# A change to a kernel

A Trainium2 kernel in raw Bass. Each change is traced through the code before it is run; then its result is given, and at the end why.

## The inputs

From the reference program:

~~~python
kernel_name = 'mk_flamingo_gated_d4_seqx_r8_d970b9'
~~~

The reference program's inputs, by name, type and shape:

~~~text
x: float32 [4, 256, 256]
ctx_512: float32 [4, 256, 64]
g_xattn: float32 [4]
g_ffn: float32 [4]
L0_xattn_Wq: float32 [64, 64]
L0_xattn_Wk: float32 [64, 64]
L0_xattn_gamma_raw: float32 []
L0_ffn_gate_w: float32 [16, 256]
L0_ffn_w13: float32 [16, 352, 256]
L0_ffn_w2: float32 [16, 256, 176]
L0_ffn_sw13: float32 [704, 256]
L0_ffn_sw2: float32 [256, 352]
L1_xattn_Wq: float32 [2048, 256]
L1_xattn_w_kc_q: float32 [16, 128, 192]
L1_xattn_w_kc_kv: float32 [16, 128, 64]
L1_xattn_W_qr: float32 [16, 192, 64]
L1_xattn_W_kr: float32 [16, 64, 64]
L1_xattn_Wo: float32 [256, 2048]
L1_ffn_w1: float32 [704, 256]
L1_ffn_w2: float32 [704, 256]
L1_ffn_w3: float32 [256, 704]
L2_xattn_Wc: float32 [256, 256]
L2_xattn_bc: float32 [256]
L2_ffn_W_base: float32 [256, 256]
L2_ffn_b_base: float32 [256]
L2_ffn_W_router: float32 [8, 256]
L2_ffn_A_w: float32 [8, 8, 256]
L2_ffn_B_w: float32 [8, 256, 8]
L3_xattn_Wq: float32 [256, 256]
L3_xattn_Wkv_expand: float32 [512, 64]
L3_xattn_Wout: float32 [256, 256]
L3_ffn_Wr: float32 [256, 8]
L3_ffn_br: float32 [8]
L3_ffn_Wd: float32 [8, 256, 16]
L3_ffn_bd: float32 [8, 16]
L3_ffn_Wu: float32 [8, 16, 256]
L3_ffn_bu: float32 [8, 256]
~~~

## The kernel

This version passes the check below. Parts that the changes do not touch are left out, as marked.

~~~python
from contextlib import ExitStack
import concourse.bass as bass
from concourse import mybir
F32 = mybir.dt.float32
BF16 = mybir.dt.bfloat16
ACT = mybir.ActivationFunctionType
ALU = mybir.AluOpType
AX = mybir.AxisListType.X
P = 128
NB = 4
S = 256
D = 256
TILES = NB * S // P
NH = 16
# ... lines 15 to 27 left out
KEY_HEADS = {"grouped": 4, "causal": NH}
ROWS = 6 * 16
ALL_ROWS = ROWS + 3
PHASES = ["moe", "latent", "ternary", "grouped", "lora", "causal", "adapter"]
ATTENTIONS = ("latent", "grouped", "causal")
FILLS = {
    "moe": {0: 7, 1: 6, 2: 7, 3: 6, 4: 7, 5: 6, 6: 1, 7: 3},
    "ternary": {0: 2, 1: 2, 2: 2, 6: 1, 7: 1},
    "lora": {0: 1, 1: 1, 6: 1, 7: 1},
    "adapter": {0: 1, 1: 1, 6: 1, 7: 1},
}
def front(phase, b):
    if phase == "latent":
        return [(i % 2, "q", b, i) for i in range(NH // 2)]
# ... lines 42 to 48 stand in the diff
        return [(h % 2, "s", b, h) for h in (2 * n, 2 * n + 1)] if b < NB and 0 <= n < NH // 2 else []
    order = front(phase, 0)
    for hp in range(NH // 2 + 1):
        if stacked:
            order += scores(0, hp - 1)
            if hp < NH // 2:
                order += stacks(phase, 0, hp)
        else:
            order += scores(0, hp)
    order += [(7, "turn", 0, 0), (7, "max", 0, 0)]
    if stacked:
        order += front(phase, 1)
    for b in range(NB):
        ahead = b + 1 < NB
        if ahead and not stacked:
# ... lines 64 to 70 stand in the diff
                order.append((6, "o", b, hp - 1 if phase == "latent" else hp // 2 - 1))
            if not stacked:
# ... lines 73 to 87 stand in the diff
    banks[7].append("first")
    for phase in PHASES:
        if phase in ATTENTIONS:
            for bank, what, b, k in attention_fills(phase):
                banks[bank].append((phase, what, b, k))
        else:
# ... lines 94 to 102 left out
def fill(phase, bank, b, k):
    return fills_before(phase, bank) + b * FILLS[phase][bank] + k + 1
def fill_at(phase, what, b, k=0):
    for bank, keys in BANK_FILLS.items():
        if (phase, what, b, k) in keys:
            return bank, keys.index((phase, what, b, k)) + 1
    raise KeyError((phase, what, b, k))
def build(nc, a, out):
    with ExitStack() as ctx:
# ... lines 112 to 115 left out
        PS = ctx.enter_context(nc.psum_tensor("PS", [P, 8, 512], F32))
# ... lines 117 to 126 left out
        identb = sb("identb", [P, P], BF16)
        ones = sb("ones", [P, P])
# ... lines 129 to 176 left out
        for slot in range(2):
            cut = areas(arena, slot * 4352)
            fold_w.append([cut(P, 4, D), cut(96, 2, 4, P), cut(DC, 4, 192), cut(DC, 4, DC),
# ... lines 180 to 183 left out
        probs = cut(P, 2, 2, 512)
# ... lines 185 to 191 left out
        OTN, OTR = cut(P, 4, S), cut(P, 4, S)
# ... lines 193 to 217 left out
        KS = [half(cut, ALL_ROWS, NH, S) for _ in range(2)]
# ... lines 219 to 239 left out
        maskT = sb("maskT", [P, P], BF16)
# ... lines 241 to 253 left out
        filled = [sem(f"bank_filled{k}") for k in range(8)]
        drained = [sem(f"bank_drained{k}") for k in range(8)]
# ... lines 256 to 266 left out
        g_step = sem("g_step")
# ... lines 268 to 274 left out
        mv_ready, rstd_ready, xn_ready = sem("mv_ready"), sem("rstd_ready"), sem("xn_ready")
# ... lines 276 to 279 left out
        parts_ready, ones_set = sem("parts_ready"), sem("ones_set")
# ... lines 281 to 284 left out
        norm_ready = sem("norm_ready")
# ... lines 286 to 295 left out
        def _(sp):
            xv = a["x"].rearrange("(t p) d -> p t d", p=P)
            sp.dma_start(ctxT[0:DC, :], a["ctxT"]).then_inc(first_loaded, 16)
            sp.dma_start(wqk0[:, :, :], a["wqk0"]).then_inc(first_loaded, 16)
            sp.dma_start(ident[:, :], a["ident"]).then_inc(first_loaded, 16)
            sp.dma_start(gates[:, :], a["gates"]).then_inc(first_loaded, 16)
            sp.dma_start(X[:, :, :], xv).then_inc(first_loaded, 16)
            def fold_group(n):
                for dst, name in zip(fold_w[n % 2], ("wq1", "wkq1T", "wqr1T", "wkr1T", "wkv1", "wo1T")):
                    sp.dma_start(dst, a[name][n]).then_inc(fold_loaded[n % 2], 16)
            fold_group(0)
            fold_group(1)
            sp.dma_start(W_r[:, :, :], a["w_r0"]).then_inc(expert_loaded, 16)
            sp.dma_start(sel_e[:, :], a["sel_e"]).then_inc(expert_loaded, 16)
            sp.dma_start(W_g[:, :, :], a["w_g0"]).then_inc(expert_loaded, 16)
            sp.dma_start(W_u[:, :, :], a["w_u0"]).then_inc(expert_loaded, 16)
            for n in range(2, FG):
                sp.wait_ge(fold_filled, 4 * (n - 2) + 4)
                fold_group(n)
            sp.dma_start(ctxN[:, :, :], a["ctx"].rearrange("(t p) d -> p t d", p=P)).then_inc(rope_loaded, 16)
            sp.dma_start(ctxNs[:, :, :], a["ctx_swapped"].rearrange("(t p) d -> p t d", p=P)) \
                .then_inc(rope_loaded, 16)
            sp.dma_start(ropeN[:, :, :, :], a["ropeN"]).then_inc(rope_loaded, 16)
            sp.dma_start(ropeT[:, :, :], a["ropeT"]).then_inc(rope_loaded, 16)
            sp.dma_start(w12[:, :, :], a["w12"]).then_inc(mlp_loaded, 16)
            full = H1 // P
            sp.dma_start(w3[:, 0:full, :], a["w3T"][0:full * P, :].rearrange("(c p) d -> p c d", p=P)) \
                .then_inc(mlp_loaded, 16)
            sp.dma_start(w3[0:H1 - full * P, full, :], a["w3T"][full * P:H1, :]).then_inc(mlp_loaded, 16)
            sp.wait_ge(graph_added, NB)
            full = F0 // P
            sp.dma_start(W_d[:, 0:full, :], a["w_d0"][0:full * P, :].rearrange("(c p) d -> p c d", p=P)) \
                .then_inc(down_loaded, 16)
            sp.dma_start(W_d[0:F0 - full * P, full, :], a["w_d0"][full * P:F0, :]).then_inc(down_loaded, 16)
            sp.wait_ge(filled[6], fill("moe", 6, NB - 1, 0))
            sp.dma_start(ctxTs, a["ctxT_swapped"]).then_inc(rope_loaded, 16)
            for dst, name in ((stack, "stack"), (wv_2, "sel_v2"), (wo_2, "wo_2"),
# ... lines 333 to 336 left out
                              (maskT[:, :], "maskT")):
                sp.dma_start(dst, a[name]).then_inc(late_loaded, 16)
            def place_max(phase):
                for b in range(NB):
                    if phase == "latent":
                        bank, value = fill_at(phase, "max", b)
                        sp.wait_ge(drained[bank], value)
                        sp.dma_start(qT1[b % 2][DC:DC + 1, :, :], NMT).then_inc(max_placed, 16)
                        continue
                    sp.wait_ge(max_split, b + 1 + (NB if phase == "causal" else 0))
                    for part in range(3):
# ... lines 348 to 353 stand in the diff
            for b in range(NB):
                sp.wait_ge(drained[6], fill("adapter", 6, b, 0))
                sp.dma_start(ov[:, 2 * b:2 * b + 2, :], X[:, 2 * b:2 * b + 2, :]).then_inc(stored, 16)
            sp.wait_ge(stored, 16 * NB)
        LATE = 16 * 18
        @block.gpsimd
        def _(pool):
# ... lines 361 to 368 left out
            def graph(b, p, nb):
# ... lines 370 to 373 left out
            def prepare(phase):
                def body(b, p, nb):
# ... lines 376 to 381 left out
            def rotate(b):
                p = b % 2
                if b >= 2:
                    bank, value = fill_at("latent", "y", b - 2)
# ... lines 386 to 410 left out
            for k, (w, c) in enumerate(((w12[:, 0:2, :], 0), (w12[:, 2:4, :], 1), (w3[:, 0:5, :], 2),
# ... lines 412 to 415 left out
                pool.tensor_scalar(less[0:parts, 0:n], wf, thr[0:parts, 1, c:c + 1], None, ALU.is_lt) \
                    .then_inc(ternary_ready, 1)
                pool.tensor_scalar(wf, wf, thr[0:parts, 0, c:c + 1], None, ALU.is_gt) \
                    .then_inc(ternary_ready, 1)
                pool.wait_ge(ternary_ready, 3 * k + 2)
                pool.tensor_tensor(wf, wf, less[0:parts, 0:n], ALU.subtract).then_inc(ternary_ready, 1)
                pool.wait_ge(ternary_ready, 3 * k + 3)
            pairs(pool, prepare("ternary"))
            for b in range(NB):
                rstd(pre_no("grouped", b) + BASE)
            pairs(pool, prepare("lora"))
            for b in range(NB):
                rstd(pre_no("causal", b) + BASE)
            for b in range(NB - 1):
                rstd(pre_no("adapter", b) + BASE)
        @block.scalar
        def _(act):
            act.wait_ge(first_loaded, 16 * N_FIRST)
            act.activation(TG[:, 0:8], gates[:, 0:8], ACT.Tanh)
            act.activation(TG[:, 8:9], gates[:, 8:9], ACT.Tanh, scale=0.5).then_inc(gates_ready, 1)
            act.activation(identb[:, :], ident[:, :], ACT.Copy).then_inc(ident_ready, 1)
# ... lines 437 to 441 left out
            for b in range(NB):
# ... lines 443 to 446 left out
                act.activation(sim[p], src, ACT.Copy, scale=0.0625)
                act.activation(sg[p], src, ACT.Tanh, scale=0.03125).then_inc(sim_scaled, 1)
# ... lines 449 to 466 left out
            def moe(b, p, nb):
                act.wait_ge(nmax_ready, b + 1)
                for i in range(2):
                    last = act.activation(EX[:, i, :], PS[:, 7, i * E0:(i + 1) * E0], ACT.Exp,
                                          bias=NMAX[:, i:i + 1], accum_out=Z[:, i:i + 1])
                last.then_inc(drained[7], 1)
                for c in range(PAIRS0):
                    g = c % 2
                    act.wait_ge(filled[g], fill("moe", g, b, c // 2))
                    if c >= 2:
                        act.wait_ge(drained[g], fill("moe", g, b, c // 2 - 1))
                    else:
                        act.wait_ge(drained[g], fill("moe", g, b, -1))
                    if c == PAIRS0 - 1:
                        act.activation(tanh_g[0:F0 % P, g, 0:S], PS[0:F0 % P, g, 0:S], ACT.Tanh, scale=0.5) \
                            .then_inc(tanh_ready, 1)
                    else:
                        act.activation(tanh_g[:, g, :], PS[:, g, :], ACT.Tanh, scale=0.5) \
                            .then_inc(tanh_ready, 1)
                    if c == 1:
                        act.wait_ge(filled[7], fill("moe", 7, b, 1))
                        act.activation(CT[p][:, :], PS[0:3 * PART, 7, 0:P].bitcast(BF16), ACT.Copy) \
                            .then_inc(drained[7], 1)
                xt_out(fill("moe", 7, b, 2), 1 - p)
            pairs(act, moe)
            def evacuate(phase, what, b, k, *copies):
                bank, value = fill_at(phase, what, b, k)
# ... lines 494 to 501 left out
            def turned_and_max(phase, b, turn_first):
                if turn_first:
                    xt_out(fill_at(phase, "turn", b)[1], (b + 1) % 2)
                evacuate(phase, "max", b, 0, (NMT, PS[0:NH, 7, 0:S]))
                if not turn_first:
                    xt_out(fill_at(phase, "turn", b)[1], (b + 1) % 2)
            latent_queries(0)
            turned_and_max("latent", 0, True)
            for b in range(NB):
                if b < NB - 1:
                    latent_queries(b + 1)
                for hp in range(NH // 2):
                    s = hp % 2
                    bank, value = fill_at("latent", "st", b, hp)
                    act.wait_ge(filled[bank], value)
                    if hp >= 2:
                        act.wait_ge(filled[6], fill_at("latent", "o", b, hp - 2)[1])
                    act.activation(probs[:, s, :, :], PS[:, bank:bank + 2, :], ACT.Exp).then_inc(drained[bank], 1)
                if b < NB - 1:
                    turned_and_max("latent", b + 1, False)
            def ternary(b, p, nb):
                for k in range(CH1):
                    m = min(P, H1 - k * P)
                    act.wait_ge(filled[k % 3], fill("ternary", k % 3, b, k // 3))
                    if k >= 2:
                        act.wait_ge(drained[(k - 2) % 3], fill("ternary", (k - 2) % 3, b, (k - 2) // 3))
                    else:
                        act.wait_ge(drained[(k + 1) % 3], fill("ternary", (k + 1) % 3, b, -1))
                    act.activation(tanh_g[0:m, k % 2, 0:S], PS[0:m, k % 3, 0:S], ACT.Tanh, scale=0.5) \
                        .then_inc(tanh1_ready, 1)
                xt_out(fill("ternary", 7, b, 0), 1 - p)
            pairs(act, ternary)
# ... lines 534 to 536 left out
            def stacks_out(phase, b, n):
                for bank, what, _, _ in stacks(phase, b, n):
                    to = QS if what == "qs" else KS
                    evacuate(phase, what, b, n, (to[b % 2][0:ROWS, 2 * n:2 * n + 2, :], PS[0:ROWS, bank, :]
                                                 .rearrange("p (a s) -> p a s", a=2)))
            def attention(phase):
                values_out(phase, 0)
                for n in range(NH // 2):
                    stacks_out(phase, 0, n)
                xt_out(fill_at(phase, "turn", 0)[1], 1)
                values_out(phase, 1)
                n = 512 if phase == "grouped" else 384
                for b in range(NB):
                    ahead = b < NB - 1
# ... lines 551 to 564 stand in the diff
                            evacuate(phase, "o", b, g - 1, (OTR[:, g - 1, :], PS[:, 6, 0:S]))
                    evacuate(phase, "o", b, 3, (OTR[:, 3, :], PS[:, 6, 0:S]))
                    if ahead:
                        xt_out(fill_at(phase, "turn", b + 1)[1], b % 2)
                    if b + 2 < NB:
                        values_out(phase, b + 2)
            attention("grouped")
            def lora(b, p, nb):
                act.wait_ge(nmax_ready, NB + b + 1)
                for i in range(2):
                    last = act.activation(EX[:, i, 0:E2], LG[:, i, 0:E2], ACT.Exp, bias=NMAX[:, i:i + 1])
                last.then_inc(exp_ready, 1)
                act.wait_ge(filled[1], fill("lora", 1, b, 0))
                act.activation(HWT[0:E2 * R2, :], PS[0:E2 * R2, 1, 0:S], ACT.Copy).then_inc(drained[1], 1)
                xt_out(fill("lora", 7, b, 0), 1 - p)
            pairs(act, lora)
            attention("causal")
            def adapter(b, p, nb):
                act.wait_ge(nmax_ready, 2 * NB + b + 1)
                for i in range(2):
                    last = act.activation(EX[:, i, 0:E3], LG[:, i, 0:E3], ACT.Exp, bias=NMAX[:, i:i + 1],
                                          accum_out=Z[:, i:i + 1])
                last.then_inc(exp_ready, 1)
                act.wait_ge(filled[1], fill("adapter", 1, b, 0))
                act.activation(HWT[:, :], PS[:, 1, 0:S], ACT.Copy)
                act.activation(WT[:, :], PS[0:E3, 1, S:2 * S], ACT.Copy).then_inc(drained[1], 1)
                if b < NB - 1:
                    xt_out(fill("adapter", 7, b, 0), 1 - p)
# ... lines 593 to 595 left out
        def _(dve):
# ... lines 597 to 608 left out
            def loop(name, body, count):
                base = v_total[0]
                def one(b, p, nb):
                    start(base + b * count)
                    body(b, p, nb)
# ... lines 614 to 618 left out
            def stats(b):
                link(dve.bn_stats(BN[:, 0, :], X[:, b * 2, :]))
                link(dve.bn_stats(BN[:, 1, :], X[:, b * 2 + 1, :]))
                part()
                dve.bn_aggr(MV[:, 0, :], BN[:, 0, :])
                dve.bn_aggr(MV[:, 1, :], BN[:, 1, :]).then_inc(mv_ready, 1)
# ... lines 625 to 632 left out
            def prepare_stats(phase, b, nb):
                stats(nb)
            def prepare_norm(phase, b, nb):
                normalise(pre_no(phase, b) + NB, nb, fill(phase, 7, b, -1))
            def add_residual(phase, b, k, gate):
                dve.wait_ge(filled[6], fill(phase, 6, b, k))
# ... lines 639 to 641 left out
                dve.wait_ge(drained[6], fill(phase, 6, b, k))
            for dst, value in ((neg_half[:, :], -0.5), (eps[:, :], 1e-5), (ones[:, :], 1.0),
# ... lines 644 to 658 left out
            def graph(b, p, nb):
                stats(b)
# ... lines 661 to 690 left out
            stats(0)
# ... lines 692 to 704 left out
            def moe(b, p, nb):
                dve.wait_ge(filled[7], fill("moe", 7, b, 0))
                dve.tensor_reduce(NMAX[:, :], PS[:, 7, 0:2 * E0].rearrange("p (a e) -> p a e", a=2), AX, ALU.max,
                                  negate=True).then_inc(nmax_ready, 1)
                dve.wait_ge(drained[7], fill("moe", 7, b, 0))
# ... lines 710 to 735 left out
                for c in range(PAIRS0):
# ... lines 737 to 742 left out
                    dve.wait_ge(drained[g], fill("moe", g, b, c // 2))
                    dve.wait_ge(filled[2 + g], fill("moe", 2 + g, b, c // 2))
                    dve.tensor_tensor(hidden[0:m, 0:n], gated[0:m, 0:n], PS[0:m, 2 + g, 0:n], ALU.mult) \
                        .then_inc(drained[2 + g], 1)
                    dve.wait_ge(drained[2 + g], fill("moe", 2 + g, b, c // 2))
                    dve.wait_ge(filled[4 + g], fill("moe", 4 + g, b, c // 2))
# ... lines 749 to 752 left out
                    if c == 8:
                        prepare_stats("moe", b, nb)
                    if c == 10:
                        prepare_norm("moe", b, nb)
# ... lines 757 to 761 left out
            link(dve.tensor_scalar(less[:, 0:3], less[:, 0:3], 1.0 / (H1 * D), 1e-8, ALU.mult, ALU.add))
            link(dve.tensor_scalar(thr[:, 0, :], less[:, 0:3], 0.5, None, ALU.mult))
            dve.tensor_scalar(thr[:, 1, :], less[:, 0:3], -0.5, None, ALU.mult).then_inc(thr_ready, 1)
            v_total[0] += 4
            def sequence():
                start(v_total[0])
# ... lines 768 to 776 stand in the diff
            def output(phase, b, gate):
                bank, value = fill_at(phase, "y", b)
                dve.wait_ge(filled[bank], value)
                xb = X[:, 2 * b:2 * b + 2, :]
                dve.scalar_tensor_tensor(xb, PS[:, bank, :].rearrange("p (a d) -> p a d", a=2), gate, xb,
                                         ALU.mult, ALU.add).then_inc(drained[bank], 1)
                dve.wait_ge(drained[bank], value)
            def maximum(phase, b, h):
                bank, value = fill_at(phase, "s", b, h)
                if h == 0:
                    dve.wait_ge(filled[7], fill_at(phase, "max", b - 1)[1] if b else fills_before(phase, 7))
                dve.wait_ge(filled[bank], value)
                if phase == "causal":
# ... lines 790 to 795 left out
            def divide(b, hp):
                k = hp % 2
                bank, value = fill_at("latent", "o", b, hp)
# ... lines 799 to 805 left out
            prepare_next("latent", 0)
            for h in range(NH):
                maximum("latent", 0, h)
            for b in range(NB):
                for hp in range(NH // 2):
                    if hp:
                        divide(b, hp - 1)
                    if b < NB - 1:
                        maximum("latent", b + 1, 2 * hp)
                        maximum("latent", b + 1, 2 * hp + 1)
                        if hp == 4:
                            prepare_next("latent", b + 1)
# ... lines 818 to 820 left out
            def ternary(b, p, nb):
                dve.wait_ge(filled[6], fill("ternary", 6, b, -1))
                for k in range(CH1):
                    m = min(P, H1 - k * P)
                    dve.wait_ge(tanh1_ready, b * CH1 + k + 1)
                    dve.scalar_tensor_tensor(HD[0:m, k, :], tanh_g[0:m, k % 2, 0:S], 1.0,
                                             PS[0:m, k % 3, S:2 * S], ALU.add, ALU.mult) \
                        .then_inc(drained[k % 3], 1)
                prepare_stats("ternary", b, nb)
                prepare_norm("ternary", b, nb)
# ... lines 831 to 838 stand in the diff
                if bank is None:
                    link(taken)
                else:
                    taken.then_inc(drained[bank], 1)
                    dve.wait_ge(drained[bank], value)
                link(dve.tensor_copy(parts[1], rest_))
                dve.tensor_tensor(parts[2], rest_, parts[1], ALU.subtract).then_inc(ready, 1)
                dve.wait_ge(ready, n)
            def split_operands(phase, b):
                n = 2 * b + (2 * NB if phase == "causal" else 0)
                if phase == "grouped":
                    bank, value = (7, fills_before(phase, 7)) if b == 0 else fill_at(phase, "turn", b - 1)
# ... lines 851 to 855 left out
                for k, (what, parts) in enumerate((("q", QP), ("k", KP))):
                    bank, value = fill_at(phase, what, b)
# ... lines 858 to 860 left out
            def split_max(phase, b):
                bank, value = fill_at(phase, "max", b)
                dve.wait_ge(filled[bank], value)
                split([NM3[:, k, :] for k in range(3)], PS[0:NH, bank, 0:S], RM[:, :], max_split,
                      b + 1 + (NB if phase == "causal" else 0), bank, value)
            def over_denominator(phase, b, g):
                bank, value = fill_at(phase, "den", b, g)
                dve.wait_ge(filled[bank], value)
                dve.reciprocal(RD[:, g % 2, :], PS[:, bank, 0:S]).then_inc(drained[bank], 1)
                dve.wait_ge(drained[bank], value)
                dve.tensor_tensor(OTN[:, g, :], OTR[:, g, :], RD[:, g % 2, :], ALU.mult).then_inc(norm_ready, 1)
            def attention(phase, gate):
                sequence()
                split_operands(phase, 0)
                prepare_next(phase, 0)
# ... lines 876 to 878 left out
                split_operands(phase, 1)
                for b in range(NB):
                    ahead = b < NB - 1
                    for hp in range(NH // 2 + 1):
                        if ahead and hp:
# ... lines 884 to 894 stand in the diff
                    output(phase, b, gate)
                sequence_end()
            attention("grouped", TG[:, 2:3])
            def top_two():
                part()
# ... lines 900 to 902 left out
            def lora(b, p, nb):
                dve.wait_ge(filled[0], fill("lora", 0, b, 0))
# ... lines 905 to 929 left out
                prepare_stats("lora", b, nb)
                prepare_norm("lora", b, nb)
                add_residual("lora", b, 0, TG[:, 6:7])
            loop("lora", lora, 11)
            attention("causal", TG[:, 3:4])
            for b in range(NB):
                start(v_total[0])
                dve.wait_ge(filled[0], fill("adapter", 0, b, 0))
# ... lines 938 to 964 left out
                if b < NB - 1:
                    stats(b + 1)
                    normalise(pre_no("adapter", b) + NB, b + 1, fill("adapter", 7, b, -1))
# ... lines 968 to 970 left out
        def _(pe):
            mm = pe.matmul
# ... lines 973 to 977 left out
            for k in range(2):
                for n in range(2):
                    last = mm(PS[0:DC, 4 + 2 * k + n, :], wqk0[:, k, :], ctxT[0:DC, n * 512:(n + 1) * 512],
# ... lines 981 to 983 left out
            for b in range(NB):
                for i in range(2):
                    last = mm(PS[:, b, i * S:(i + 1) * S], qk0[:, 0, (2 * b + i) * P:(2 * b + i + 1) * P],
# ... lines 987 to 1038 left out
            def free(phase, k, b, n):
                pe.wait_ge(drained[k], fill(phase, k, b, n - 1))
# ... lines 1041 to 1045 left out
            def moe(b, p, nb):
# ... lines 1047 to 1071 left out
                def down(c):
                    k = 4 + c % 2
                    pe.wait_ge(drained[k], fill("moe", k, b, c // 2))
# ... lines 1075 to 1077 left out
                    for f, e, f0, m in chunks(c):
                        for i in range(2):
                            last = mm(PS[:, 6, i * D:(i + 1) * D], H[0:m, c % 2, e, i * P:(i + 1) * P],
                                      W_d[0:m, f, :], start=f == 0 and i == 0, stop=f == CH0 - 1,
                                      skip_group_check=True)
                    last.then_inc(h_used if c < PAIRS0 - 1 else filled[6], 1)
                for c in range(PAIRS0):
                    up(c)
                    if c == 1:
# ... lines 1087 to 1092 left out
                        pe.wait_ge(drained[7], fill("moe", 7, b, 1))
# ... lines 1094 to 1104 left out
            mm(PS[:, 7, 0:4], ones[:, :], absum[:, :], start=True, stop=True).then_inc(abs_summed, 1)
            def begin(phase, what, b, k=0):
                bank, value = fill_at(phase, what, b, k)
                pe.wait_ge(drained[bank], value - 1)
                return bank
# ... lines 1110 to 1120 left out
            def xt_there(phase, b):
                if b == 0:
                    pe.wait_ge(drained[7], fills_before(phase, 7))
                else:
                    pe.wait_ge(drained[7], fill_at(phase, "turn", b - 1)[1])
# ... lines 1126 to 1134 left out
            def latent_scores(b, h):
                if h == 0:
                    pe.wait_ge(kv_ready, b * 4 + 4)
                    for i in (NH // 2 - 2, NH // 2 - 1):
                        bank, value = fill_at("latent", "q", b, i)
                        pe.wait_ge(drained[bank], value)
                bank = begin("latent", "s", b, h)
                for i in range(2):
                    last = mm(PS[:, bank, i * S:(i + 1) * S], qT1[b % 2][0:DC, h, i * P:(i + 1) * P],
                              KR[b % 2][0:DC, :], start=True, stop=True)
                last.then_inc(filled[bank], 1)
            def latent_exponents(b, hp):
                bank = begin("latent", "st", b, hp)
                for e in range(2):
                    for t in range(2):
                        last = mm(PS[:, bank + e, t * S:(t + 1) * S], KR[b % 2][:, t * P:(t + 1) * P],
                                  qT1[b % 2][:, 2 * hp + e, :], start=True, stop=True)
                last.then_inc(filled[bank], 1)
            def latent_values(b, hp):
                s = hp % 2
                bank, value = fill_at("latent", "st", b, hp)
                pe.wait_ge(drained[bank], value)
                bank = begin("latent", "o", b, hp)
                for e in range(2):
                    v0 = DC * (1 - e)
                    for t in range(2):
                        last = mm(PS[:, bank, e * S:(e + 1) * S], VV[b % 2][:, t, v0:v0 + P],
                                  probs[:, s, e, t * S:(t + 1) * S], start=t == 0, stop=t == 1)
# ... lines 1163 to 1168 left out
            for b in range(NB):
                ahead = b < NB - 1
                if ahead:
                    latent_queries(b + 1)
                pe.wait_ge(max_placed, (b + 1) * 16)
                for hp in range(NH // 2 + 1):
# ... lines 1175 to 1178 left out
                    if ahead and hp < NH // 2:
                        latent_scores(b + 1, 2 * hp)
                        latent_scores(b + 1, 2 * hp + 1)
                if ahead:
                    turned_max("latent", b + 1)
                    turned_next("latent", b + 1)
                bank, value = fill_at("latent", "o", b, NH // 2 - 1)
                pe.wait_ge(drained[bank], value)
                bank = begin("latent", "y", b)
                for i in range(2):
                    for hp in range(NH // 2):
                        last = mm(PS[:, bank, i * D:(i + 1) * D], OT1[:, hp, i * P:(i + 1) * P], PM[:, hp, :],
# ... lines 1191 to 1193 left out
            def ternary(b, p, nb):
                free("ternary", 7, b, 0)
                def down(k):
                    m = min(P, H1 - k * P)
                    pe.wait_ge(drained[k % 3], fill("ternary", k % 3, b, k // 3))
                    if k == 0:
                        free("ternary", 6, b, 0)
                    for i in range(2):
                        last = mm(PS[:, 6, i * D:(i + 1) * D], HD[0:m, k, i * P:(i + 1) * P], w3[0:m, k, :],
                                  start=k == 0 and i == 0, stop=k == CH1 - 1, skip_group_check=True)
                    if k == CH1 - 1:
                        last.then_inc(filled[6], 1)
                for k in range(CH1):
                    m = min(P, H1 - k * P)
                    free("ternary", k % 3, b, k // 3)
                    for w in range(2):
                        for c in range(2):
                            last = mm(PS[0:m, k % 3, w * S:(w + 1) * S], w12[:, 2 * w + c, k * P:k * P + m],
# ... lines 1212 to 1215 left out
                prepare("ternary", b)
                down(CH1 - 1)
            pairs(pe, ternary)
            pe.wait_ge(late_loaded, LATE)
            def attention(phase):
                wv, wo = (wv_2, wo_2) if phase == "grouped" else (wv_3, wo_3)
                causal = phase == "causal"
                key_heads = KEY_HEADS[phase]
                def operands(b):
                    context = ctxT[:, b * S:(b + 1) * S]
                    if causal:
                        xt_there(phase, b)
                        bank = begin(phase, "q", b)
                        for g in range(2):
                            for c in range(2):
                                last = mm(PS[:, bank, g * S:(g + 1) * S], wq_3[:, c, g * P:(g + 1) * P],
                                          XT[b % 2][:, c, :], start=c == 0, stop=c == 1)
                        last.then_inc(filled[bank], 1)
                        bank = begin(phase, "k", b)
                        for g in range(2):
                            last = mm(PS[:, bank, g * S:(g + 1) * S], wk_3[:, g * P:(g + 1) * P],
                                      context[0:DC, :], start=True, stop=True)
                        last.then_inc(filled[bank], 1)
                    for t in range(2):
# ... lines 1240 to 1248 stand in the diff
                        parts, rows = (KP, P if causal else DC) if keys else (QP, P)
                        for e in range(2):
                            h = 2 * n + e
                            for k in range(3):
                                last = mm(PS[0:ROWS, bank, e * S:(e + 1) * S], stack[0:rows, 3 * keys + k, h % 8, :],
                                          parts[0:rows, k, h // 8, :], start=k == 0, stop=k == 2)
                        last.then_inc(filled[bank], 1)
                def key_head(h):
                    return h * key_heads // NH
                def there(b, n):
                    for what, m in (("qs", n), ("ks", key_head(2 * n) // 2)):
                        bank, value = fill_at(phase, what, b, m)
                        pe.wait_ge(drained[bank], value)
                def scores(b, h):
                    if h % 2 == 0:
                        there(b, h // 2)
                    bank = begin(phase, "s", b, h)
                    for i in range(2):
                        n = P if causal and i == 0 else S
                        last = mm(PS[:, bank, i * S:i * S + n], QS[b % 2][0:ROWS, h, i * P:(i + 1) * P],
                                  KS[b % 2][0:ROWS, key_head(h), 0:n], start=True, stop=not causal)
                        if causal:
                            last = mm(PS[:, bank, i * S + i * P:i * S + (i + 1) * P], identb[:, :], maskS[:, :],
# ... lines 1272 to 1297 stand in the diff
                            last = mm(PS[32 * j:32 * j + 32, 6, q0:S], VB[b % 2][:, t, h * 32:(h + 1) * 32],
                                      probs[:, s, e, t * S:t * S + S - q0], start=t == 0, stop=t == 1,
                                      skip_group_check=True)
                    last.then_inc(probs_used if s == 0 else filled[6], 1)
                def denominators(b, g):
                    bank, value = fill_at(phase, "o", b, g)
                    pe.wait_ge(drained[bank], value)
                    bank = begin(phase, "den", b, g)
                    mm(PS[:, bank, 0:S], sel_den[:, :], OTR[:, g, :], start=True, stop=True) \
                        .then_inc(filled[bank], 1)
                operands(0)
                for hp in range(NH // 2 + 1):
                    if hp:
# ... lines 1311 to 1317 stand in the diff
                for b in range(NB):
# ... lines 1319 to 1350 stand in the diff
                free("lora", 7, b, 0)
                free("lora", 0, b, 0)
                n = E2 + E2 * R2
                for i in range(2):
                    for c in range(2):
                        last = mm(PS[:, 0, i * n:(i + 1) * n], XT[p][:, c, i * P:(i + 1) * P], ra_2[:, c, :],
# ... lines 1357 to 1359 left out
                for i in range(2):
                    y = PS[:, 6, i * D:(i + 1) * D]
                    for c in range(2):
                        mm(y, XT[p][:, c, i * P:(i + 1) * P], wb_2[:, c, :], start=c == 0 and i == 0, stop=False,
                           skip_group_check=True)
                    mm(y, ones[0:1, :], biasb_2, start=False, stop=False, skip_group_check=True)
                pe.wait_ge(drained[0], fill("lora", 0, b, 0))
# ... lines 1367 to 1371 left out
                pe.wait_ge(drained[1], fill("lora", 1, b, 0))
                for i in range(2):
                    last = mm(PS[:, 6, i * D:(i + 1) * D], HWT[0:E2 * R2, i * P:(i + 1) * P], bt_2,
                              start=False, stop=True, skip_group_check=True)
                last.then_inc(filled[6], 1)
            pairs(pe, lora)
            attention("causal")
            for b in range(NB):
# ... lines 1380 to 1383 left out
                for i in range(2):
                    for c in range(2):
                        mm(PS[:, 0, i * n:(i + 1) * n], XT[p][:, c, i * P:(i + 1) * P], dr_3[:, c, :],
                           start=c == 0, stop=False)
                    last = mm(PS[:, 0, i * n:(i + 1) * n], ones[0:1, :], bdr_3, start=False, stop=True)
                last.then_inc(filled[0], 1)
                pe.wait_ge(drained[0], fill("adapter", 0, b, 0))
# ... lines 1391 to 1397 left out
                pe.wait_ge(drained[1], fill("adapter", 1, b, 0))
                free("adapter", 6, b, 0)
                for i in range(2):
                    y = PS[:, 6, i * D:(i + 1) * D]
                    mm(y, HWT[:, i * P:(i + 1) * P], wu_3, start=True, stop=False)
                    last = mm(y, WT[:, i * P:(i + 1) * P], bu_3, start=False, stop=True)
                last.then_inc(filled[6], 1)
def kernel(**inputs):
    import ml_dtypes
    import numpy as np
    import concourse.bacc as bacc
    from concourse.bass_utils import run_bass_kernel_spmd
    f32 = np.float32
    g = {k: np.asarray(v) for k, v in inputs.items()}
    arrays = {}
    def chunked(w, c=P):
        return w.reshape(w.shape[0] // c, c, w.shape[1]).transpose(1, 0, 2)
    arrays["x"] = g["x"].reshape(NB * S, D)
    ctx = g["ctx_512"].reshape(NB * S, DC)
    swapped = np.concatenate([ctx[:, DC // 2:], ctx[:, :DC // 2]], axis=1)
    arrays["ctx"], arrays["ctxT"] = ctx, ctx.T
    arrays["ctx_swapped"], arrays["ctxT_swapped"] = swapped, swapped.T
    gates = np.concatenate([g["g_xattn"], g["g_ffn"], g["L0_xattn_gamma_raw"].reshape(1)])
    arrays["gates"] = np.broadcast_to(gates, (P, 9))
    arrays["ident"] = np.eye(P, dtype=f32)
    arrays["wqk0"] = np.stack([g["L0_xattn_Wq"].T, g["L0_xattn_Wk"].T], axis=1)
    w13, sw13 = g["L0_ffn_w13"], g["L0_ffn_sw13"]
    arrays["w_g0"] = chunked(np.concatenate([w13[:, :I0].reshape(-1, D), sw13[:2 * I0]]).T)
    arrays["w_u0"] = chunked(np.concatenate([w13[:, I0:].reshape(-1, D), sw13[2 * I0:]]).T)
    arrays["w_d0"] = np.concatenate([g["L0_ffn_w2"].transpose(0, 2, 1).reshape(-1, D), g["L0_ffn_sw2"].T])
    arrays["w_r0"] = chunked(g["L0_ffn_gate_w"].T)
    sel = np.zeros((3, PART, F0), f32)
    for f in range(F0):
        sel[:, min(f // I0, E0), f] = 1.0
    arrays["sel_e"] = sel.reshape(3 * PART, F0).astype(ml_dtypes.bfloat16)
    def groups(w):
        return w.reshape(4, 4, *w.shape[1:])
    arrays["wq1"] = groups(g["L1_xattn_Wq"].reshape(NH, P, D)).transpose(0, 2, 1, 3)
    arrays["wkq1T"] = groups(g["L1_xattn_w_kc_q"]).reshape(4, 4, P, 2, 96).transpose(0, 4, 3, 1, 2)
    arrays["wqr1T"] = groups(g["L1_xattn_W_qr"]).transpose(0, 3, 1, 2)
    arrays["wkr1T"] = groups(g["L1_xattn_W_kr"]).transpose(0, 3, 1, 2)
    arrays["wkv1"] = groups(g["L1_xattn_w_kc_kv"]).transpose(0, 2, 1, 3)
    arrays["wo1T"] = groups(g["L1_xattn_Wo"].T.reshape(NH, P, D)).transpose(0, 2, 1, 3)
    inv = (f32(1.0) / np.power(f32(10000.0), np.arange(0, DC, 2, dtype=f32) / f32(DC))).astype(f32)
    freq = np.arange(S, dtype=f32)[:, None] * inv[None, :]
    cos, sin = np.repeat(np.cos(freq), 2, axis=1), np.repeat(np.sin(freq), 2, axis=1)
    sin = np.concatenate([-sin[:, :DC // 2], sin[:, DC // 2:]], axis=1)
    rope = np.stack([cos, sin])
    arrays["ropeN"] = rope.reshape(2, 2, P, DC).transpose(2, 1, 0, 3)
    arrays["ropeT"] = rope.transpose(2, 0, 1)
    w12 = np.concatenate([chunked(g["L1_ffn_w1"].T), chunked(g["L1_ffn_w2"].T)], axis=1)
    arrays["w12"], arrays["w3T"] = w12, g["L1_ffn_w3"].T
    def slots(rows, cols=0):
        return np.zeros((rows, NH, 32), f32)
# ... lines 1452 to 1456 left out
    arrays["sel_v2"] = v2.reshape(DC + 1, 512)
# ... lines 1458 to 1461 left out
    arrays["wk_3"], arrays["wv_3"] = wkv[:D].T, v3.reshape(DC + 1, 512)
    arrays["wq_3"] = chunked(g["L3_xattn_Wq"].T)
    pairings = ((0, 1, 0, 1, 0, 2), (0, 0, 1, 1, 2, 0))
    stack = np.zeros((8, 16, 6, 8, 6, 16), f32)
    for keys in range(2):
# ... lines 1467 to 1472 stand in the diff
        o[:, :16] = w.T.reshape(NH, 16, D)
        if name == "wo_2":
            o[0, 16] = g["L2_xattn_bc"]
        arrays[name] = chunked(o.reshape(512, D))
    arrays["wb_2"] = chunked(g["L2_ffn_W_base"].T)
    ra = np.concatenate([g["L2_ffn_W_router"], g["L2_ffn_A_w"].reshape(-1, D)]).T
    arrays["ra_2"] = chunked(ra)
    arrays["bt_2"] = g["L2_ffn_B_w"].transpose(0, 2, 1).reshape(E2 * R2, D)
    arrays["biasb_2"] = g["L2_ffn_b_base"].reshape(1, D)
    wd = g["L3_ffn_Wd"].transpose(1, 0, 2).reshape(D, E3 * R3)
    arrays["dr_3"] = chunked(np.concatenate([wd, g["L3_ffn_Wr"]], axis=1))
    arrays["bdr_3"] = np.concatenate([g["L3_ffn_bd"].reshape(-1), g["L3_ffn_br"]]).reshape(1, -1)
    arrays["wu_3"] = g["L3_ffn_Wu"].reshape(E3 * R3, D)
    arrays["bu_3"] = g["L3_ffn_bu"]
    den = np.zeros((P, P), f32)
    for j in range(4):
        den[32 * j + 16, 32 * j:32 * j + 32] = 1.0
    arrays["sel_den"] = den
    later = np.where(np.arange(P)[None, :] > np.arange(P)[:, None], f32(-1e38), f32(0.0))
    arrays["maskS"] = later.astype(ml_dtypes.bfloat16)
    arrays["maskT"] = later.T.astype(ml_dtypes.bfloat16)
    nc = bacc.Bacc("TRN2", target_bir_lowering=False, num_devices=1)
    arrays = {f"in_{k}": np.ascontiguousarray(v) for k, v in arrays.items()}
    aps = {k[3:]: nc.dram_tensor(k, v.shape, mybir.dt.from_np(v.dtype), kind="ExternalInput").ap()
           for k, v in arrays.items()}
    out = nc.dram_tensor("out", (NB * S, D), F32, kind="ExternalOutput").ap()
    build(nc, aps, out)
    got = run_bass_kernel_spmd(nc, [arrays], core_ids=[0]).results[0]["out"]
    return got.reshape(NB, S, D)
~~~

## The check

Each version is built for the chip and then run in the instruction-level simulator with its race detector on. The run must end, and the outputs must be finite and agree with the reference within bounds. A version can fail by a data race, a semaphore race, a deadlock, NaN or inf, wrong values, a read of memory that it has not written, or a refusal by the build. The simulator fills memory that was never written with NaN and refuses most reads of bytes that still belong to an earlier tile. The race detector takes semaphore waits and drains, with what follows from them, as order. Queue order serves between TensorE's matmuls and transposes, except in the row-tile case below; on another engine it does not order a compute instruction's write after an earlier compute instruction's read, whatever the distance. It also counts as data races, when nothing orders them, two engines on one PSUM bank and 32-partition quadrant, reads included; two matmuls from different row tiles of one tiling mode into one bank and quadrant; and two Pool instructions in which different Q7 cores both read or both write the same 16 partitions, the cores being counted from each operand's start partition. A wait on an engine's compute instruction covers its earlier compute instructions. Most reads of SBUF or PSUM bytes last written under another tensor's name are refused, padding included.

## Change 1, to the kernel above

~~~diff
--- before.py
+++ after.py
@@ -42,7 +42,7 @@
     projected = [(0, "q", b, 0), (1, "k", b, 0)] if phase == "causal" else []
     return projected + [(t, "v", b, t) for t in range(2)]
 def stacks(phase, b, n):
-    return [(0, "qs", b, n)] + ([(1, "ks", b, n)] if n < KEY_HEADS[phase] // 2 else [])
+    return [(5, "qs", b, n)] + ([(5, "ks", b, n)] if n < KEY_HEADS[phase] // 2 else [])
 def attention_fills(phase):
     stacked = phase != "latent"
     def scores(b, n):
@@ -64,7 +64,8 @@
             order += front(phase, b + 1)
         for hp in range(NH // 2 + 1):
             if hp < NH // 2:
-                order.append((2 + 2 * (hp % 2), "st", b, hp))
+                order += [(2 + (b * NH + h) % 3, "st", b, h) for h in (2 * hp, 2 * hp + 1)] if stacked \
+                    else [(2 + 2 * (hp % 2), "st", b, hp)]
             if stacked:
                 order += scores(b + 1, hp - 1)
             if hp and (phase == "latent" or hp % 2 == 0):
@@ -73,15 +74,15 @@
                 order += scores(b + 1, hp)
             elif ahead and hp < NH // 2:
                 order += stacks(phase, b + 1, hp)
-            if stacked and hp >= 3 and hp % 2:
+            if stacked and hp in (3, 5):
                 order.append((7, "den", b, (hp - 3) // 2))
         if ahead:
             order += [(7, "max", b + 1, 0), (7, "turn", b + 1, 0)]
         if stacked:
-            order.append((7, "den", b, 3))
+            order += [(7, "den", b, 2), (7, "den", b, 3)]
             if b + 2 < NB:
                 order += front(phase, b + 2)
-        order.append((7, "y", b, 0))
+        order.append((6 if stacked else 7, "y", b, 0))
     return order
 def all_fills():
     banks = {k: ["start"] for k in range(8)}
@@ -348,6 +349,9 @@
                         row = ROWS + part
                         sp.dma_start(QS[b % 2][row:row + 1, :, :], NM3[:, part, :]).then_inc(max_placed, 16)
             place_max("latent")
+            sp.wait_ge(filled[6], fill("ternary", 6, NB - 1, 0))
+            for p in range(2):
+                sp.dma_start(KS[p][ROWS:ALL_ROWS, :, :], a["key_ones"]).then_inc(ones_set, 16)
             place_max("grouped")
             place_max("causal")
             ov = out.rearrange("(t p) d -> p t d", p=P)
@@ -551,14 +555,15 @@
                     half = 4 * b if phase == "grouped" else 4 * b + 4 * NB
                     for hp in range(NH // 2):
                         s, g = hp % 2, hp // 2
-                        bank, value = fill_at(phase, "st", b, hp)
-                        act.wait_ge(filled[bank], value)
                         if g and s == 0:
                             act.wait_ge(probs_used, half + g)
                         elif g:
                             act.wait_ge(filled[6], fill_at(phase, "o", b, g - 1)[1])
-                        act.activation(probs[:, s, :, 0:n], PS[:, bank:bank + 2, 0:n], ACT.Exp, scale=0.25) \
-                            .then_inc(drained[bank], 1)
+                        for e in range(2):
+                            bank, value = fill_at(phase, "st", b, 2 * hp + e)
+                            act.wait_ge(filled[bank], value)
+                            act.activation(probs[:, s, e, 0:n], PS[:, bank, 0:n], ACT.Exp, scale=0.25) \
+                                .then_inc(drained[bank], 1)
                         if ahead:
                             stacks_out(phase, b + 1, hp)
                         if s == 0 and g:
@@ -768,9 +773,10 @@
             def sequence_end():
                 v_total[0] = done[0] + done[1]
                 start(v_total[0])
-            def prepare_next(phase, b):
+            def prepare_next(phase, b, counted=False):
                 nb = (b + 1) % NB
-                stats(nb)
+                if not counted:
+                    stats(nb)
                 at_ = [n + 1 for n, key in enumerate(BANK_FILLS[7])
                        if key == (phase, "turn", b - 1, 0)] or [fills_before(phase, 7)]
                 normalise(pre_no(phase, b) + NB, nb, at_[0])
@@ -831,8 +837,6 @@
                 add_residual("ternary", b, 0, CA[:, 2:3])
             loop("ternary", ternary, 2)
             dve.wait_ge(late_loaded, LATE)
-            for p in range(2):
-                dve.memset(KS[p][ROWS:ALL_ROWS, :, :], 1.0).then_inc(ones_set, 1)
             def split(parts, source, rest_, ready, n, bank=None, value=None):
                 link(dve.tensor_copy(parts[0], source))
                 taken = dve.tensor_tensor(rest_, source, parts[0], ALU.subtract)
@@ -884,11 +888,14 @@
                             maximum(phase, b + 1, 2 * hp - 2)
                             maximum(phase, b + 1, 2 * hp - 1)
                             if hp == 4:
-                                prepare_next(phase, b + 1)
-                        if hp >= 3 and hp % 2:
+                                stats((b + 2) % NB)
+                            if hp == 6:
+                                prepare_next(phase, b + 1, True)
+                        if hp in (3, 5):
                             over_denominator(phase, b, (hp - 3) // 2)
                     if ahead:
                         split_max(phase, b + 1)
+                    over_denominator(phase, b, 2)
                     over_denominator(phase, b, 3)
                     if b + 2 < NB:
                         split_operands(phase, b + 2)
@@ -1240,9 +1247,11 @@
                         bank = begin(phase, "v", b, t)
                         mm(PS[:, bank, :], context[:, t * P:(t + 1) * P], wv, start=True, stop=True) \
                             .then_inc(filled[bank], 1)
-                def stacked(b, n):
+                def stacked(b, n, kind):
                     done = 2 * b + (2 * NB if causal else 0)
                     for bank, what, _, _ in stacks(phase, b, n):
+                        if what != kind:
+                            continue
                         keys = what == "ks"
                         pe.wait_ge(parts_ready, done + keys + 1)
                         begin(phase, what, b, n)
@@ -1272,26 +1281,25 @@
                                       start=False, stop=True)
                     last.then_inc(filled[bank], 1)
                 def exponents(b, hp):
-                    bank = begin(phase, "st", b, hp)
-                    for e in range(2):
-                        h = 2 * hp + e
+                    for h in (2 * hp, 2 * hp + 1):
+                        bank = begin(phase, "st", b, h)
                         for t in range(2):
                             q0 = P if causal and t == 1 else 0
-                            last = mm(PS[:, bank + e, t * S:t * S + S - q0],
+                            last = mm(PS[:, bank, t * S:t * S + S - q0],
                                       KS[b % 2][:, key_head(h), t * P:(t + 1) * P],
                                       QS[b % 2][:, h, q0:S], start=True, stop=not causal)
                             if causal:
-                                last = mm(PS[:, bank + e, t * S:t * S + P], identb[:, :], maskT[:, :],
+                                last = mm(PS[:, bank, t * S:t * S + P], identb[:, :], maskT[:, :],
                                           start=False, stop=True)
-                    last.then_inc(filled[bank], 1)
+                        last.then_inc(filled[bank], 1)
                 def values(b, hp):
                     s, g = hp % 2, hp // 2
-                    bank, value = fill_at(phase, "st", b, hp)
-                    pe.wait_ge(drained[bank], value)
                     if s == 0:
                         begin(phase, "o", b, g)
                     for e in range(2):
                         h = 2 * hp + e
+                        bank, value = fill_at(phase, "st", b, h)
+                        pe.wait_ge(drained[bank], value)
                         j = h % 4
                         for t in range(2):
                             q0 = P if causal and t == 1 else 0
@@ -1311,7 +1319,8 @@
                         scores(0, 2 * hp - 2)
                         scores(0, 2 * hp - 1)
                     if hp < NH // 2:
-                        stacked(0, hp)
+                        stacked(0, hp, "qs")
+                        stacked(0, hp, "ks")
                 turned_next(phase, 0)
                 turned_max(phase, 0)
                 operands(1)
@@ -1319,32 +1328,34 @@
                     ahead = b < NB - 1
                     before = NB + (3 * NB if causal else 0)
                     pe.wait_ge(max_placed, (b * 3 + before + 3) * 16)
-                    pe.wait_ge(ones_set, 2)
+                    pe.wait_ge(ones_set, 32)
                     for hp in range(NH // 2 + 1):
                         if hp < NH // 2:
                             exponents(b, hp)
                         if ahead and hp:
                             scores(b + 1, 2 * hp - 2)
                             scores(b + 1, 2 * hp - 1)
+                        if ahead and hp < NH // 2:
+                            stacked(b + 1, hp, "qs")
                         if hp:
                             values(b, hp - 1)
                         if ahead and hp < NH // 2:
-                            stacked(b + 1, hp)
-                        if hp >= 3 and hp % 2:
+                            stacked(b + 1, hp, "ks")
+                        if hp in (3, 5):
                             denominators(b, (hp - 3) // 2)
                     if ahead:
                         turned_max(phase, b + 1)
                         turned_next(phase, b + 1)
+                    denominators(b, 2)
                     denominators(b, 3)
                     if b + 2 < NB:
                         operands(b + 2)
-                    pe.wait_ge(norm_ready, (b + (NB if causal else 0)) * 4 + 4)
                     bank = begin(phase, "y", b)
-                    for i in range(2):
-                        y = PS[:, bank, i * D:(i + 1) * D]
-                        for g in range(4):
-                            last = mm(y, OTN[:, g, i * P:(i + 1) * P], wo[:, g, :],
-                                      start=g == 0, stop=g == 3)
+                    for g in range(4):
+                        pe.wait_ge(norm_ready, (b + (NB if causal else 0)) * 4 + g + 1)
+                        for i in range(2):
+                            last = mm(PS[:, bank, i * D:(i + 1) * D], OTN[:, g, i * P:(i + 1) * P], wo[:, g, :],
+                                      start=g == 0 and i == 0, stop=g == 3, skip_group_check=True)
                     last.then_inc(filled[bank], 1)
             attention("grouped")
             def lora(b, p, nb):
@@ -1467,6 +1478,7 @@
         for block, part in enumerate(pairings[keys]):
             for h in range(8):
                 stack[h, :, 3 * keys + part, h, block, :] = np.eye(16)
+    arrays["key_ones"] = np.ones((3, NH, S), ml_dtypes.bfloat16)
     arrays["stack"] = stack.reshape(P, 6, 8, ROWS).astype(ml_dtypes.bfloat16)
     for name, w in (("wo_2", g["L2_xattn_Wc"]), ("wo_3", g["L3_xattn_Wout"])):
         o = np.zeros((NH, 32, D), f32)
~~~

### Trace

1. Hunks in order.
- `stacks`: qs from bank 0 and ks from bank 1, both now in bank 5.
- `attention_fills`: stacked `st` becomes one fill per head in bank `2 + (b * NH + h) % 3`. `den` 2 moves to after max/turn. `y` moves to bank 6 when stacked.
- SP: after `filled[6]` of the last ternary fill, two DMAs write `KS[p][ROWS:ALL_ROWS]` from `key_ones`, 16 each on `ones_set`.
- ACT: exponentials per head; the `probs` guards move first.
- DVE: `stats` and `normalise` are split over hp 4 and hp 6, the memsets go, `over_denominator(2)` moves.
- PE: `stacked` split by kind, `exponents` and `values` per head, `ones_set` wait 32, `den` 2 moved, `y` loops g outside with a `norm_ready` wait per g.
- Host: `key_ones`, bf16 (3, 16, 256).

2. Do the bank lists match PE issue order? Bank 5: the list gives qs(n), ks(n), qs(n+1). PE issues `stacked(b + 1, hp, "qs")`, values, then `"ks"`, and the next hp follows. In grouped, ks exists only for n < 2, filtered by the same `stacks` list on PE and ACT. Bank 7 per b: den0 at hp 3, den1 at hp 5, max, turn, den2, den3. PE does `turned_max`, `turned_next`, `denominators(b, 2)`, `(b, 3)`, which is the same. Bank 6: o0..o3, then y; PE agrees. Banks 0 and 1 keep s, then the front of b+2.

3. Per-head `st` banks. b=0: h 0,1,2,3 go to 2,3,4,2. b=1: 16%3=1, so h=0 goes to 3, while b=0 h=15 used 2+0=2. b=3, h=15: 63%3=0 gives bank 2. PE fills in that head order and ACT drains in it. Each `begin` waits `drained[bank] >= value - 1`. One semaphore increment goes with each fill on both sides.

4. Banks 3 and 5 were written in latent under the counters of banks 2 and 4. Can grouped overwrite bank 3 or 5 while a latent exponential reads it? `latent_values` has PE wait on `drained[bank]` of every latent `st`, and that ACT instruction read both `bank` and `bank+1`. PE has therefore already waited for those reads. The counters of 3 and 5 carry start and moe fills only; the body of `fills_before` is left out, but latent never added keys there.

5. Deadlock between PE and ACT, middle trip b=0, hp=4. PE: exponents heads 8 and 9 need the drains of heads 5 and 6. ACT did 5 in its hp 2 trip and 6 at the head of its hp 3 trip. That trip needs `filled[6]` of o0, produced by values(1) in PE's hp 2 trip. Next, qs(4) needs ks(3) (or qs(3)) drained, by ACT's hp 3 `stacks_out`. Values(3) is odd, so has no begin. In ACT's hp 4 trip the exponentials need `probs_used` from values(2), issued at PE hp 3. `stacks_out` then waits ks(4), which PE issues after values(3), whose exponentials are done.
At PE hp 5, values(4) begins o2 and needs o1 drained, which ACT does at the end of its hp 4 trip. No cycle. The last trip, hp 8, has only scores and values(7).

6. First trip across b. Values(1,0) begins o0, needing y(0) drained by DVE `output`. DVE reaches it after `over_denominator(3)` and `split_operands(2)`, and PE had issued all their fills before y(0). Setup: PE's `stacked(0, hp)` waits only for ACT, which runs `values_out(phase, 0)` and then the stacks. It holds.

7. `probs` reuse. For s=0, g=1 the wait is `half + 1`, which is values(b,0) done. For g=0 and b>0, ACT has evacuated o3 of b-1, and that fill comes after all of that batch's values. Causal reads 0:384, and the two fills cover 0:256 and 256:384. No unwritten word.

8. `y` in bank 6: `start=g == 0 and i == 0`. By the Trainium skill's PSUM page, first_mm clears the bits of the whole bank on the quadrants written, so the i=1 matmul without start overwrites columns 256:512 and later g accumulate. M is 128, so every quadrant is cleared, and no group from `o` remains open. `begin` waits for o3's drain. OTN[g] is complete at `norm_ready` 4b+g+1: DVE increments in g order.

9. Buffer reuse around `den`. RD has two slots. Does reciprocal g=2 overwrite RD[0] before TT g=0 has read it, on the same DVE queue? The g=1 call waits on its own `drained[bank]` after its reciprocal, which follows TT 0 and so covers it. The g=2 wait covers TT 1 in the same way for g=3. OTR[0] rewritten for b+1: ACT waits for o0(b+1), whose PE begin waited for y(b)'s drain by DVE, after every TT and every den matmul of b. OTN is rewritten only after `output(b)` waited for y's fill.

10. Split preparation. b=0: stats(2) at hp 4, and `prepare_next(phase, 1, True)` normalises nb=2. b=2: `(2 + 2) % NB` = 0 and nb = 0; X[0] was updated by `output(phase, 0)`. MV is untouched between, since the maxima and `over_denominator(1)` do not name it. PE's `turned_next` comes after hp 8. The bodies of `link`, `part` and `normalise` are left out; the total number of calls is unchanged.

11. The ones. Previously DVE wrote them after `filled[6]` of the last ternary fill. SP now waits for the same value, and what DVE did afterwards is only the residual on X. PE's last down matmul follows its waits on all HD writes (hence the tanh reads) and the transposes. Latent's DMA into `qT1` was awaited by PE through `max_placed`. The older users of those rows are ordered by the wait on `filled[6]`; the offsets themselves are left out.
A reader of KS rows 96:99 is `exponents` only, after `ones_set >= 32`, the full count of two DMAs. Scores read `0:ROWS`. The `stacks_out` writes stop at ROWS. Both dtypes are bf16, so the SP queue needs no cast, and [3, 16, 256] matches. `max_placed` is a different semaphore and SP's order cannot stall it: the ternary fill precedes all grouped work.

12. Waits that named bank 7's y. `fill_at("latent", "y", ...)` still finds bank 7. For lora, `fills_before` on 7 now ends with den 3, and on 6 with y. `free("lora", 7, 0, 0)` still implies every earlier drain, turn(3) included. Lora's bank 6 start stands on omitted lines 1357 to 1359, which presumably free it.

13. QP/KP reuse: qs(b+1,7) and ks(b+1,7) are issued before `turned_next` and `operands(b + 2)`. The splits of b+2 wait for the q fill (causal) or, as far as printed, the turn drain (grouped). Both come after those matmuls.

14. Weighing: no fault on the printed lines. The riskiest new access is the SP write of KS rows 96:99, closed by `sp.wait_ge(filled[6], fill("ternary", 6, NB - 1, 0))` before it and `pe.wait_ge(ones_set, 32)` after it. Second is the shared bank 5, closed by `begin(phase, what, b, n)`. The forecast is that the version passes, with the remaining risk in the omitted offset and helper lines.

Verdict before the run: it passes the check (chance of passing: 85 in 100).

### Result

The version passed the check.

## Why change 1 passed

A near version failed with a data race:

~~~text
RaceCondition: Serialization hazard (Pool instruction with Q7 core 0 writing SBUF partitions 96-111 then Pool instruction with Q7 core 6 writing SBUF partitions 96-111): the earlier instruction is Pool instruction #79 and engine Pool is only synchronized with Pool instructions through #77 when the current instruction issues; two Q7 cores both reading, or both writing, the same 16 SBUF partitions at the same time can corrupt data and hang the Pool engine (seen on trn2 hardware). Make the Pool engine wait for the earlier instruction's completion before it issues the current one.
Earlier instruction:
[cut]
~~~

From that version to this one:

~~~diff
--- before.py
+++ after.py
@@ -350,4 +350,7 @@
                         sp.dma_start(QS[b % 2][row:row + 1, :, :], NM3[:, part, :]).then_inc(max_placed, 16)
             place_max("latent")
+            sp.wait_ge(filled[6], fill("ternary", 6, NB - 1, 0))
+            for p in range(2):
+                sp.dma_start(KS[p][ROWS:ALL_ROWS, :, :], a["key_ones"]).then_inc(ones_set, 16)
             place_max("grouped")
             place_max("causal")
@@ -423,7 +426,4 @@
                 pool.wait_ge(ternary_ready, 3 * k + 3)
             pairs(pool, prepare("ternary"))
-            pool.wait_ge(filled[6], fill("ternary", 6, NB - 1, 0))
-            for p in range(2):
-                pool.memset(KS[p][ROWS:ALL_ROWS, :, :], 1.0).then_inc(ones_set, 1)
             for b in range(NB):
                 rstd(pre_no("grouped", b) + BASE)
@@ -1329,5 +1329,5 @@
                     before = NB + (3 * NB if causal else 0)
                     pe.wait_ge(max_placed, (b * 3 + before + 3) * 16)
-                    pe.wait_ge(ones_set, 2)
+                    pe.wait_ge(ones_set, 32)
                     for hp in range(NH // 2 + 1):
                         if hp < NH // 2:
@@ -1479,4 +1479,5 @@
             for h in range(8):
                 stack[h, :, 3 * keys + part, h, block, :] = np.eye(16)
+    arrays["key_ones"] = np.ones((3, NH, S), ml_dtypes.bfloat16)
     arrays["stack"] = stack.reshape(P, 6, 8, ROWS).astype(ml_dtypes.bfloat16)
     for name, w in (("wo_2", g["L2_xattn_Wc"]), ("wo_3", g["L3_xattn_Wout"])):
~~~

The easiest place to break was who writes `KS[p][ROWS:ALL_ROWS, :, :]`, three rows starting at partition 96. Here SP copies them from `key_ones` by DMA, after `sp.wait_ge(filled[6], fill("ternary", 6, NB - 1, 0))`. PE reads them only after `pe.wait_ge(ones_set, 32)`, the full 16 for each of two DMAs. An SP-issued DMA uses no Q7 core.

The near version wrote the rows with `pool.memset(...)` behind the same ternary wait. The settled rule is that Q7 cores are counted from the operand's start partition, so a memset starting at 96 puts core 0 on partitions 96-111. An operand starting at 0 puts core 6 there.

The message names core 0, then core 6, both writing 96-111, with Pool synchronized only through #77 and the earlier instruction being #79. That is likely the second memset, followed by an instruction of `rstd`, whose body is left out. PE's wait on `ones_set` did not make Pool wait. Moving the writes to SP removes that Pool instruction. The message supplies the rule that Pool must wait for the earlier instruction's completion before it issues the current one.

Much of the rest of the change holds through per-bank counts, such as `begin` waiting on `value - 1`.

On a chip. No chip run of this version is shown, and a pass in the simulator leaves that open.

The trace in hindsight. Step 6 is wrong to say that PE's `stacked(0, hp)` waits only for ACT: it also waits on `parts_ready`, which DVE raises in `split_operands(phase, 0)`. DVE makes that call before its maxima, so the conclusion stands. Step 13 names ks(b+1,7), which exists only in the causal phase, since grouped has ks for n < 2 alone. Step 11 decided it: SP waits for the last ternary fill, and the reader waits for 2 × 16 = 32. The recount agrees elsewhere: heads 8 and 9 take banks 4 and 2, last used by heads 5 and 6; `probs_used` is awaited at `half + 2` in ACT's hp 4 trip; b=2 gives `(2 + 2) % NB` = 0.

Steps 4, 10 and 11 rested partly on left-out bodies or offsets, and step 12 guessed that omitted lines "presumably free it". The pass settles those doubts for the checker. The trace did not discuss Pool as an alternative writer; this version has none for these rows.

To carry over. When a small write at a nonzero start partition moves between engines, count Q7 cores from that start if it lands on Pool, and look for a wait or an explicit drain on Pool between it and any other Pool instruction in which a different Q7 core writes those 16 partitions. If it lands on a DMA, check the wait before it and the reader's full multiple of 16.
